# A change to a kernel

A Trainium2 kernel in raw Bass. Each change is traced through the code before it is run; then its result is given, and at the end why.

## The inputs

The reference program's inputs, by name, type and shape:

~~~text
x: float32 [2, 1024, 256]
cond_1024: float32 [2, 256]
L0_attn_Wq: float32 [256, 256]
L0_attn_Wk: float32 [256, 256]
L0_attn_Wv: float32 [256, 256]
L0_attn_conv_q: float32 [256, 4]
L0_attn_conv_k: float32 [256, 4]
L0_attn_conv_v: float32 [256, 4]
L0_attn_Wb: float32 [256, 4]
L0_attn_fir_s: float32 [256, 3]
L0_attn_fir_m: float32 [256, 15]
L0_attn_fir_l: float32 [256, 64]
L0_attn_gW1: float32 [5376, 512]
L0_attn_gb1: float32 [512]
L0_attn_gW2: float32 [512, 20]
L0_attn_gb2: float32 [20]
L0_attn_log_tau: float32 [4]
L0_attn_eps_logit: float32 [4, 5]
L0_attn_norm_w: float32 [64]
L0_attn_Wo: float32 [256, 256]
L0_cond2_W: float32 [256, 512]
L0_cond2_b: float32 [256]
L0_cond2_alpha: float32 [256]
L0_ffn_gate_w: float32 [8, 256]
L0_ffn_gate_b: float32 [8]
L0_ffn_w1: float32 [8, 1024, 256]
L0_ffn_b1: float32 [8, 1024]
L0_ffn_w2: float32 [8, 256, 1024]
L0_ffn_b2: float32 [8, 256]
~~~

## The kernel

This version passes the check below. Parts that the changes do not touch are left out, as marked.

~~~python
from collections import namedtuple
from contextlib import ExitStack
import math
import numpy as np
import concourse.bass as bass
from concourse import mybir
F32 = mybir.dt.float32
ALU = mybir.AluOpType
ACT = mybir.ActivationFunctionType
AX = mybir.AxisListType
P = 128
B, T, D = 2, 1024, 256
C = D // P
J = C * B
H, DV = 4, 64
NP = 5
NS = 4
SUB = 4
DT = 0.001
PER_DT = float(np.float32(1) / np.float32(DT))
KQ = 4
FIR = (3, 15, 64)
FPAD = max(FIR)
CH = 64
CHUNKS = T // CH
HF = 512
E, EH = 8, 1024
N = 512
SEG = 128
# ... lines 30 to 35 stand in the diff
def keep_clock(nc, m, bank, times):
    for _ in range(times):
        nc.tensor.matmul(bank[:, 0:P], m.eye[:], m.ones[:], start=True, stop=True)
class Shared:
    pass
def load_and_spike(nc, d, m):
    PARTS = 2
    TU = T // PARTS
    SU = TU * SUB
    UNITS = PARTS * J
    RING = J
    HALF = float(1.5 * 2 ** 23)
    I16 = mybir.dt.int16
    with ExitStack() as own:
        sb = lambda n, s, t=F32: own.enter_context(nc.sbuf_tensor("spike_" + n, s, t))
        sem = lambda n: m.early.enter_context(nc.semaphore("spike_" + n))
        v0 = sb("v0", [P, J])
        v_start = sb("v_start", [P, J])
        rate1 = [m.mix.w1h[:, i] for i in range(2)]
        rate4 = [sb(f"rate4_{i}", [P, TU]) for i in range(2)]
        rate = [sb(f"rate{i}", [P, SU]) for i in range(RING)]
        line = [sb(f"line{i}", [P, SUB, TU]) for i in range(2)]
        volt = [sb(f"volt{i}", [P, SU]) for i in range(RING)]
        count = [sb(f"count{i}", [P, 2 + SU], I16) for i in range(RING)]
        over = [sb(f"over{i}", [P, 2 + SU], I16) for i in range(RING)]
        spikes = [sb(f"spikes{i}", [P, SU], I16) for i in range(RING)]
        outside = sb("outside", [P, SU], mybir.dt.bfloat16)
        bad = sb("bad", [P, 2 * UNITS])
        low = sb("low", [P, 1])
        mid = sb("mid", [P, 1])
        mid_up = sb("mid_up", [P, 1])
        found = own.enter_context(nc.sbuf_tensor("found", [P, 2], F32))
        found_int = own.enter_context(nc.sbuf_tensor("found_int", [1, 1], mybir.dt.int32))
        exact_v = sb("exact", [P, 5, J])
        pick = sb("pick", [P, 2 * P])
        W_TILES = NS * NP * H * DV // P
        W_CHUNK = 5
        CHUNKS = W_TILES // W_CHUNK
        wbuf = sb("wbuf", [P, 2, W_CHUNK, HF])
        w_bank = own.enter_context(nc.psum_tensor("w_bank", [P, HF], F32))
        bad_sum = own.enter_context(nc.psum_tensor("bad_sum", [P, 2 * UNITS], F32))
        (v_in, pick_in, next_in, edge_set, w_used, started, rated, rated4, spread, summed, lined, rounded,
         counted, scanned2, flagged, recounted, corrected, scanned3, checked, spiked, joined,
         exact) = map(sem, (
             "v_in", "pick_in", "next_in", "edge_set", "w_used", "started", "rated", "rated4", "spread", "summed",
             "lined", "rounded", "counted", "scanned2", "flagged", "recounted", "corrected", "scanned3", "checked",
             "spiked", "joined", "exact"))
        w_in = [sem(f"gate_w_in{i}") for i in range(2)]
        x_in = [sem(f"x_in{j}") for j in range(J)]
        m.done_with = [*x_in, v_in, pick_in, next_in, edge_set, w_used, started, rated, rated4, spread, summed, lined, rounded, counted, scanned2,
                       flagged, recounted, corrected, scanned3, checked, spiked, joined, exact, *w_in]
        w_stat = d.gW1[D:, :].rearrange("(k p) n -> p k n", p=P)
        x_of = lambda u: m.xT[:, u % J, u // J * TU:(u // J + 1) * TU]
        block = own.enter_context(nc.Block())
        @block.sync
        def _(sp):
            for c in range(C):
                sp.dma_start(v0[:, c * B:(c + 1) * B], d.condT[c * P:(c + 1) * P]).then_inc(v_in, 16)
            for j in range(J):
                c, b = divmod(j, B)
                sp.dma_start(m.xT[:, j, :], d.xT[c * P:(c + 1) * P, b]).then_inc(x_in[j], 16)
            sp.dma_start(pick[:], d.c_pick).then_inc(pick_in, 16)
            for ch in range(CHUNKS):
                if ch >= 2:
                    sp.wait_ge(w_used, ch - 1)
                sp.dma_start(wbuf[:, ch % 2], w_stat[:, ch * W_CHUNK:(ch + 1) * W_CHUNK, :]).then_inc(w_in[ch % 2], 16)
            for i, (a, cw) in enumerate(((d.Wq, d.conv_q), (d.Wk, d.conv_k), (d.Wv, d.conv_v))):
                sp.dma_start(m.w_qkv[:, i], a.rearrange("(c p) n -> p c n", p=P)).then_inc(next_in, 16)
                sp.dma_start(m.w_conv[:, i], cw.rearrange("(c p) n -> p c n", p=P)).then_inc(next_in, 16)
            sp.dma_start(m.w_beta, d.Wb.rearrange("(c p) n -> p c n", p=P)).then_inc(next_in, 16)
            sp.dma_start(m.heads, d.c_heads).then_inc(next_in, 16)
            sp.wait_ge(next_in, 8 * 16)
        @block.gpsimd
        def _(pool):
            for i in range(RING):
                nc.gpsimd.memset(count[i][:, 0:2], 0.0).then_inc(edge_set, 1)
                nc.gpsimd.memset(over[i][:, 0:2], 0.0).then_inc(edge_set, 1)
            nc.gpsimd.memset(low[:], -(1.0 - 2.0 ** -24)).then_inc(edge_set, 1)
            nc.gpsimd.memset(mid[:], -0.5).then_inc(edge_set, 1)
            nc.gpsimd.memset(mid_up[:], -0.5 + 2.0 ** -24).then_inc(edge_set, 1)
            pool.wait_ge(edge_set, 2 * RING + 3)
        @block.scalar
        def _(act):
# ... lines 119 to 143 left out
            def emit(u):
                part, j = divmod(u, J)
                act.wait_ge(corrected, u + 1)
                nc.scalar.activation(m.hs[:, j, part * TU:(part + 1) * TU],
# ... lines 148 to 175 left out
        def _(pe):
            pe.wait_ge(pick_in, 16)
            for ch in range(CHUNKS):
                pe.wait_ge(w_in[ch % 2], 16 * (ch // 2 + 1))
                for i in range(W_CHUNK):
                    pair, a = divmod(ch * W_CHUNK + i, NS // 2)
                    at = P - 64 * a - pair
                    last = nc.tensor.matmul(w_bank[:], pick[:, at:at + P], wbuf[:, ch % 2, i, :],
                                            start=(ch == 0 and i == 0), stop=(ch == CHUNKS - 1 and i == W_CHUNK - 1))
# ... lines 185 to 188 left out
        def _(dve):
# ... lines 190 to 193 left out
            def lines(u):
                part, j = divmod(u, J)
# ... lines 196 to 200 left out
                if part:
# ... lines 202 to 277 left out
def project(nc, d, m):
    with ExitStack() as own:
        sb = lambda n, s: own.enter_context(nc.sbuf_tensor("proj_" + n, s, F32))
        sem = lambda n: m.middle.enter_context(nc.semaphore("proj_" + n))
# ... lines 282 to 287 left out
        spread = m.mix.w1h[:].rearrange("p c n -> p (c n)").rearrange("p (g n) -> p g n", n=P)
# ... lines 289 to 358 left out
                            pe.wait_ge(unit_ready, again(g) + 1)
                        nc.tensor.matmul(room(g)[:], spread[:, g % GROUPS, :], rn[which][:], start=True,
                                         stop=True).then_inc(spread_psum, 1)
        @block.gpsimd
        def _(pool):
            nc.gpsimd.memset(pre[:, :, 0:KQ - 1], 0.0).then_inc(padded, 1)
            nc.gpsimd.memset(m.v[:, :, 0:FPAD], 0.0).then_inc(padded, 1)
            pool.wait_ge(padded, 2)
        @block.scalar
        def _(act):
            def silu(u):
                i, j = UNITS[u]
                act.wait_ge(conv_ready, u + 1)
                nc.scalar.activation(dst[i](j), y[:, u % 2, :], ACT.Silu).then_inc(silu_ready, 1)
                if u < NORMED:
                    if u >= 2:
                        act.wait_ge(sum_ready, u // 2)
                    act.wait_ge(silu_ready, u + 1)
                    nc.scalar.activation(sq[:, u % 2, :], dst[i](j), ACT.Square).then_inc(sq_ready, 1)
            act.wait_ge(padded, 1)
            for u, (i, j) in enumerate(UNITS):
                c = j // B
                act.wait_ge(proj_ready, u + 1)
                if u >= 2:
                    act.wait_ge(conv_ready, u - 1)
                nc.scalar.copy(pre[:, u % 2, KQ - 1:], pj[u % 2][:]).then_inc(pre_ready, 1)
                if u >= TAPS_FROM:
                    act.wait_ge(pre_ready, u + 1)
                    act.wait_ge(silu_ready, u - 1)
                    nc.scalar.activation(y[:, u % 2, :], pre[:, u % 2, 0:T], ACT.Copy, scale=wc[:, i, c, 0:1]).then_inc(tap_ready, 1)
                if u:
                    silu(u - 1)
                if u in ROOT_AT:
                    which = ROOT_AT.index(u)
                    act.wait_ge(sum_ready, 2 * which + 2)
                    if which:
                        act.wait_ge(rn_ready, 1)
                    nc.scalar.activation(nrm[:], ps[which][:], ACT.Sqrt, bias=m.eps6[:]).then_inc(root_ready, 1)
                if u == 7:
                    act.wait_ge(beta_psum, len(BETA_AT))
                    by_head = pb[0][:, 0:B * TILES * H].rearrange("p (b i c e) -> p i c b e", b=B, i=TILES, c=C)
                    for e in range(2):
                        for half in range(2):
                            to = m.beta[e * DV:(e + 1) * DV].rearrange("p (i h) (c b) -> p i h c b", h=2, b=B)
                            nc.scalar.activation(to[:, :, half], by_head[half * DV:(half + 1) * DV, :, :, :, e],
                                                 ACT.Sigmoid).then_inc(beta_ready, 1)
            silu(len(UNITS) - 1)
            act.wait_ge(silu_ready, len(UNITS))
        @block.vector
        def _(dve):
            dve.wait_ge(padded, 1)
            for u, (i, j) in enumerate(UNITS):
                c = j // B
                out = y[:, u % 2, :]
                dve.wait_ge(pre_ready, u + 1)
                if u < TAPS_FROM:
                    if u >= 2:
                        dve.wait_ge(silu_ready, u - 1)
                    nc.vector.tensor_scalar(out, pre[:, u % 2, 0:T], wc[:, i, c, 0:1], None, ALU.mult).then_inc(first_tap, 1)
                    dve.wait_ge(first_tap, u + 1)
                else:
                    dve.wait_ge(tap_ready, u + 1 - TAPS_FROM)
                for k in range(1, KQ):
                    if k > 1:
                        dve.wait_ge(conv_step, (KQ - 2) * u + k - 1)
                    nc.vector.scalar_tensor_tensor(out, pre[:, u % 2, k:k + T], wc[:, i, c, k:k + 1], out,
                                                   ALU.mult, ALU.add).then_inc(conv_step if k < KQ - 1 else conv_ready, 1)
                if u in ROOT_AT:
                    which = ROOT_AT.index(u)
                    dve.wait_ge(root_ready, which + 1)
                    nc.vector.reciprocal(rn[which][:], nrm[:]).then_inc(rn_ready, 1)
                if u in SPREAD_AT:
                    for g in range(*SPREAD_AT[u]):
                        which, at = divmod(g, GROUPS)
                        dve.wait_ge(spread_psum, g + 1)
                        x = LENGTHS[which][:, at // HALVES, at % HALVES * N:(at % HALVES + 1) * N]
                        nc.vector.tensor_tensor(x, x, room(g)[:], ALU.mult).then_inc(unit_ready, 1)
            dve.wait_ge(unit_ready, 2 * GROUPS)
def fir(nc, d, m):
    TILES = B * T // P
# ... lines 439 to 454 stand in the diff
            [own.enter_context(nc.psum_tensor(f"fir_{n}_bank{i}", [P, N], F32)) for i in range(2)] for n in "vyzs")
        (taps_in, cleared, v_psum, vt_ready, short_step, short_ready, y_psum, y_ready, z_psum, z_ready, s_psum,
         s_ready, v_path) = map(sem, (
             "taps_in", "cleared", "v_psum", "vt_ready", "short_step", "short_ready", "y_psum", "y_ready", "z_psum",
             "z_ready", "s_psum", "s_ready", "v_path"))
        band_in = [sem(f"band_in{i}") for i in range(RING)]
        m.done_in_fir = [taps_in, cleared, v_psum, vt_ready, short_step, short_ready, y_psum, y_ready, z_psum, z_ready,
                         s_psum, s_ready, v_path, *band_in]
        short = m.xT
        V_BANKS = WINDOWS // 2
        S_BANKS = TILES // 2
        LONG_AT = (2, 1)
        block = own.enter_context(nc.Block())
        @block.sync
        def _(sp):
            sp.dma_start(taps[:], d.fir_s.rearrange("(c p) n -> p c n", p=P)).then_inc(taps_in, 16)
# ... lines 471 to 486 stand in the diff
                nc.gpsimd.tensor_copy(m.path[:, b * T // P:(b + 1) * T // P, NP - 1, :],
                                      vt[:, b * CHUNKS:(b + 1) * CHUNKS, :].rearrange(
                                          "p (i h) v -> p i h v", h=2)[:, :, 1]).then_inc(v_path, 1)
            pool.wait_ge(v_path, B)
        @block.tensor
        def _(pe):
            for i in range(V_BANKS):
                if i >= 2:
                    pe.wait_ge(vt_ready, i - 1)
                for w in range(2 * i, 2 * i + 2):
                    b, t0 = w // CHUNKS, w % CHUNKS * CH
                    for c in range(C):
                        at = w % 2 * D + c * P
                        last = nc.tensor.transpose(v_bank[i % 2][:, at:at + P], m.v[:, c * B + b, t0:t0 + P], m.eye[:])
# ... lines 501 to 514 stand in the diff
                pe.wait_ge(y_ready, n + 1)
                if n >= 2:
                    pe.wait_ge(z_ready, 4 * (n - 1))
                for r in range(PER):
                    last = nc.tensor.transpose(z_bank[n % 2][:, r * P:(r + 1) * P], y[n % 2][:, r * P:(r + 1) * P],
                                               m.eye[:])
                last.then_inc(z_psum, 1)
            def short_turned(i):
                pe.wait_ge(short_ready, J)
                if i >= 2:
                    pe.wait_ge(s_ready, i - 1)
                for a in range(2 * i, 2 * i + 2):
                    b, t0 = divmod(a * P, T)
                    for c in range(C):
                        at = a % 2 * D + c * P
                        last = nc.tensor.transpose(s_bank[i % 2][:, at:at + P], short[:, c * B + b, t0:t0 + P], m.eye[:])
                last.then_inc(s_psum, 1)
            for n in range(STEPS + 1):
                if n < STEPS:
                    filtered(n)
                if n:
                    turned(n - 1)
                if n >= STEPS - S_BANKS and n < STEPS:
                    short_turned(n - STEPS + S_BANKS)
        @block.scalar
        def _(act):
            for i in range(V_BANKS):
                act.wait_ge(v_psum, i + 1)
                nc.scalar.copy(vt[:, 2 * i:2 * i + 2, :].rearrange("p w v -> p (w v)"),
                               v_bank[i % 2][:]).then_inc(vt_ready, 1)
            def short_out(i):
                act.wait_ge(s_psum, i + 1)
                nc.scalar.copy(m.path[:, 2 * i:2 * i + 2, 0, :],
                               s_bank[i % 2][:].rearrange("p (a v) -> p a v", v=D)).then_inc(s_ready, 1)
            for n in range(STEPS):
                act.wait_ge(y_psum, n + 1)
                if n >= 2:
                    act.wait_ge(z_psum, n - 1)
                nc.scalar.copy(y[n % 2], y_bank[n % 2][:]).then_inc(y_ready, 1)
                if n >= STEPS - S_BANKS:
                    short_out(n - STEPS + S_BANKS)
            act.wait_ge(s_ready, S_BANKS)
        @block.vector
        def _(dve):
            dve.wait_ge(taps_in, 16)
            for j in range(J):
                out = short[:, j, :]
                nc.vector.tensor_scalar(out, m.v[:, j, FPAD - S_TAPS + 1:FPAD - S_TAPS + 1 + T], taps[:, j // B, 0:1], None,
                                        ALU.mult).then_inc(short_step, 1)
            for k in range(1, S_TAPS):
                off = FPAD - S_TAPS + 1 + k
                for j in range(J):
                    out = short[:, j, :]
                    dve.wait_ge(short_step, (k - 1) * J + j + 1)
                    nc.vector.scalar_tensor_tensor(out, m.v[:, j, off:off + T], taps[:, j // B, k:k + 1], out, ALU.mult,
                                                   ALU.add).then_inc(short_step if k < S_TAPS - 1 else short_ready, 1)
            dve.wait_ge(short_ready, J)
            for n in range(STEPS):
                dve.wait_ge(z_psum, n + 1)
                for f in range(2):
                    for half in range(2):
                        to = m.path[half * CH:(half + 1) * CH, :, LONG_AT[f], n * STEP:(n + 1) * STEP]
                        z = z_bank[n % 2][f * CH:(f + 1) * CH].rearrange("p (r q i h) -> p i r q h", r=PER, q=G, h=2)
                        nc.vector.tensor_copy(to.rearrange("p i (r q) -> p i r q", q=G),
                                              z[:, :, :, :, half]).then_inc(z_ready, 1)
            dve.wait_ge(z_ready, 4 * STEPS)
def attend(nc, d, m):
    g = m.mix
    PH = NP * H
    HALF = CHUNKS // 2
    CJ = HALF * J
    BLK = CH // 2
    PER = N // BLK
    with ExitStack() as own:
        sb = lambda n, s: own.enter_context(nc.sbuf_tensor("delta_" + n, s, F32))
        sem = lambda n: m.whole.enter_context(nc.semaphore("delta_" + n))
        upto = sb("upto", [P, CH])
        raw = [sb(f"raw{h}", [P, 2, CJ, BLK]) for h in range(2)]
        diag, off = ([x[:, i] for x in raw] for i in range(2))
        below = g.w1h[:].rearrange("p c n -> p (c n)").rearrange("p (i q) -> p i q", q=BLK)
# ... lines 595 to 603 left out
        tt = m.xT[:].rearrange("p j t -> p (j t)").rearrange("p (x i) -> p x i", i=CH)
        loc, kt, rest, us, state = ([sb(f"{n}{i}", [P, J, CH]) for i in range(2)]
                                    for n in ("loc", "kt", "rest", "us", "state"))
        bank = lambda n: own.enter_context(nc.psum_tensor("delta_" + n, [P, N], F32))
        wide = lambda x: x[:, 0:J * CH].rearrange("p (j t) -> p j t", j=J)
# ... lines 609 to 611 left out
        (upto_in, cleared, raw_psum, diag_ready, turned_ready, raw_ready, moved, scaled, set_, grown_ready, inv_ready, inv_scaled, tt_ready,
         top_ready, mid_psum, mid_ready, low_psum, low_ready, k_psum, kt_ready, l_psum, loc_ready, r_psum, rest_ready,
         u_psum, us_ready, s_psum, state_ready, o_psum, o_ready) = map(sem, (
             "upto_in", "cleared", "raw_psum", "diag", "turned", "raw_ready", "moved", "scaled", "set", "grown", "inv", "inv_scaled",
             "tt", "top", "mid_psum", "mid", "low_psum", "low", "k_psum", "kt", "l_psum", "loc", "r_psum", "rest",
             "u_psum", "us", "s_psum", "state", "o_psum", "o"))
        hd = lambda e: slice(e * CH, (e + 1) * CH)
        blk = lambda e, x: slice(e * CH + x * BLK, e * CH + (x + 1) * BLK)
# ... lines 620 to 637 left out
        def _(pool):
            for e in range(2):
                nc.gpsimd.memset(tt[blk(e, 1), :, 0:BLK], 0.0).then_inc(cleared, 1)
            pool.wait_ge(cleared, 2)
            nc.gpsimd.memset(g.st[:], 0.0).then_inc(g.st_set, 1)
            pool.wait_ge(g.st_set, 1)
            nc.gpsimd.memset(g.st[:, :, 31:32], 1.0).then_inc(g.st_set, 1)
# ... lines 645 to 651 left out
        def _(pe):
            now = lambda n: slice(n * CH, (n + 1) * CH)
            def raws(h):
                def product(to, use, row, col):
                    for x in range(PER):
                        n, j = divmod(use * PER + x, J)
                        for e in range(2):
                            side = lambda b: m.k[hd(e), j, n * CH + b * BLK:n * CH + (b + 1) * BLK]
# ... lines 660 to 702 left out
            def turned_k(n):
                if n:
                    pe.wait_ge(kt_ready, n)
                by_pair(k_bank, lambda e, j: m.k[hd(e), j, now(n)], lambda e, j: m.eye[hd(e), hd(e)], True, k_psum)
            def local(n):
                if n:
                    pe.wait_ge(loc_ready, n)
                by_pair(l_bank, lambda e, j: m.k[hd(e), j, now(n)], lambda e, j: m.q[hd(e), j, now(n)], True, l_psum)
# ... lines 711 to 718 left out
            def rest_k(n):
                pe.wait_ge(state_ready, n)
                by_pair(r_bank, lambda e, j: m.k[hd(e), j, now(n)], lambda e, j: state[n % 2][hd(e), j, :], False, r_psum)
# ... lines 722 to 726 left out
            def output_state(n):
                if n:
                    pe.wait_ge(o_ready, 2 * n)
                    by_pair(o_bank, lambda e, j: m.q[hd(e), j, now(n)], lambda e, j: state[n % 2][hd(e), j, :], True, None)
# ... lines 731 to 742 left out
            pe.wait_ge(cleared, 2)
# ... lines 744 to 766 left out
        def _(act):
            def raw_out(h):
                for g in range(RAWS):
                    now = slice(g * PER, (g + 1) * PER)
                    act.wait_ge(raw_psum, 2 * (h * RAWS + g) + 1)
                    nc.scalar.copy(diag[h][:, now, :].rearrange("p x t -> p (x t)"), p_bank[0][:]).then_inc(diag_ready, 1)
                    act.wait_ge(raw_psum, 2 * (h * RAWS + g) + 2)
                    for e in range(2):
                        nc.scalar.copy(off[h][blk(e, 0), now, :].rearrange("p x t -> p (x t)"),
# ... lines 776 to 791 left out
            def tt_out(h):
                act.wait_ge(turned_ready, h + 1)
                if h == 0:
                    act.wait_ge(cleared, 2)
# ... lines 796 to 843 left out
        def _(dve):
# ... lines 845 to 885 left out
            def local(n):
                dve.wait_ge(l_psum, n + 1)
                nc.vector.tensor_tensor(loc[n % 2][:], l_bank, upto[:].unsqueeze(1).broadcast_to([P, J, CH]),
                                        ALU.mult).then_inc(loc_ready, 1)
            def sums(a):
                at = lambda x: g.st[:, a, x:x + EARLY * H]
# ... lines 892 to 943 left out
def mix_room(nc, m, life):
    g = Shared()
    PH = NP * H
    sb = lambda n, s: life.enter_context(nc.sbuf_tensor("mix_" + n, s, F32))
    sem = lambda n: m.whole.enter_context(nc.semaphore("mix_" + n))
    g.st = sb("st", [P, B * T // P, P])
# ... lines 950 to 955 left out
    m.mix = g
def mix(nc, d, m):
# ... lines 958 to 960 left out
    g = m.mix
# ... lines 962 to 964 left out
    with ExitStack() as own:
        sb = lambda n, s: own.enter_context(nc.sbuf_tensor("mix_" + n, s, F32))
        sem = lambda n: m.whole.enter_context(nc.semaphore("mix_" + n))
# ... lines 968 to 1035 left out
        def _(act):
            def square(a):
                if a >= 2:
                    act.wait_ge(s.sq_sums, a - 1)
                now = late(a)
                nc.scalar.activation(sq[:, a % 2, now.start:], path(a)[:, now.start:], ACT.Square).then_inc(s.sq_ready, 1)
# ... lines 1042 to 1050 left out
            def norm(n):
                act.wait_ge(s.sq_sums, TILES * (n + 1))
                st = g.st[:, n * TILES:(n + 1) * TILES]
                nc.scalar.activation(st[:, :, 96:96 + PH], st[:, :, 32:32 + PH], ACT.Sqrt,
# ... lines 1055 to 1118 left out
        def _(pe):
            def hidden(n):
                b, t0 = where(n)
                pe.wait_ge(s.norm_ready, n + 1)
                for k in range(TILES):
                    last = nc.tensor.transpose(st_bank[:, k * P:(k + 1) * P], g.st[:, n * TILES + k, :], m.eye[:])
# ... lines 1125 to 1144 left out
            def project(x):
                a0, a1 = PARTS[x]
                n, cols = a0 // TILES, slice(a0 % TILES * P, ((a1 - 1) % TILES + 1) * P)
# ... lines 1148 to 1211 left out
        def _(dve):
            def sums(a):
                now = late(a)
                at = lambda x: g.st[:, a, x:x + PH].rearrange("q (p h) -> q p h", h=H)[:, now.start:]
                x = path(a)[:, now.start:].rearrange("q p (h v) -> q p h v", v=DV)
# ... lines 1217 to 1219 left out
                nc.vector.tensor_reduce(at(32), sq[:, a % 2, now.start:].rearrange("q p (h v) -> q p h v", v=DV), AX.X,
# ... lines 1221 to 1284 left out
            def residual(x):
                a0, a1 = PARTS[x]
                b, t0 = divmod(a0 * P, T)
                cols = slice(a0 % TILES * P, ((a1 - 1) % TILES + 1) * P)
# ... lines 1289 to 1334 left out
    g.before = sb("moe_before", [P, P])
# ... lines 1336 to 1342 left out
def tokens_of(x, a, c):
    b, t0 = divmod(a * P, T)
    off = x.shape[2] - T
    return x[:, c * B + b, off + t0:off + t0 + P]
def recur(nc, d, m):
# ... lines 1348 to 1353 left out
    with ExitStack() as own:
        sb = lambda n, s: own.enter_context(nc.sbuf_tensor("recur_" + n, s, F32))
        sem = lambda n: m.whole.enter_context(nc.semaphore("recur_" + n))
# ... lines 1357 to 1367 left out
        one = sb("one_step", [P, 3, J])
# ... lines 1369 to 1375 left out
        RING = 4
# ... lines 1377 to 1525 left out
        def _(dve):
# ... lines 1527 to 1541 left out
            def solve(u):
                b, t0, c = unit(u)
                r = u % UNITS
                first = 0.0 if t0 == 0 else change[:, r - C, N - 1:N]
# ... lines 1546 to 1549 left out
                nc.vector.tensor_tensor_scan(change[:, r, :], j_bank[u % RING][:], rest[:, r, :], first,
# ... lines 1551 to 1592 left out
def experts(nc, d, m, out):
# ... lines 1594 to 1596 left out
    with ExitStack() as own:
        sb = lambda n, s: own.enter_context(nc.sbuf_tensor("moe_" + n, s, F32))
        sem = lambda n: m.whole.enter_context(nc.semaphore("moe_" + n))
# ... lines 1600 to 1603 left out
        b1, order, before, edges, ids = small.b1, small.order, small.before, small.edges, small.ids
# ... lines 1605 to 1610 left out
        same = sb("same", [P, E, 1 + TILES])
        more = free_z[:, TILES * P:TILES * P + E * TOK // HALF].rearrange("p (e n) -> p e n", e=E)
        nblk = sb("nblk", [P, 1 + E])
        first = sb("first", [P, E])
# ... lines 1615 to 1639 left out
        names = ("zeros", "rows_out", "cleared", "r", "count_psum", "slots_ready", "slot_psum",
# ... lines 1641 to 1649 left out
        side = lambda x: slice(x * HALF, (x + 1) * HALF)
# ... lines 1651 to 1659 left out
        def _(pool):
            for x in (*xin, *zin):
                nc.gpsimd.memset(x[:], 0.0).then_inc(s.cleared, 1)
            pool.wait_ge(s.cleared, 4)
# ... lines 1664 to 1705 left out
        def _(pe):
# ... lines 1707 to 1740 left out
            def hidden(g, e):
                pe.wait_ge(s.xt_ready, g + 1)
                pe.wait_ge(s.w1_copied if g else s.w1_first, g if g else 1)
                for n in range(EH // N):
                    cols = slice(n * N, (n + 1) * N)
# ... lines 1746 to 1809 left out
        def _(dve):
# ... lines 1811 to 1841 left out
            nc.vector.tensor_tensor_scan(first[:], nblk[:, 0:E], nblk[:, 0:E], 0.0, ALU.add, ALU.bypass).then_inc(s.r, 1)
            n += 3
            dve.wait_ge(s.r, n)
            nc.vector.scalar_tensor_tensor(place[:], wide(first), float(HALF), by_tile, ALU.mult,
# ... lines 1846 to 1867 left out
            for part in (slice(0, TILES // 2), slice(TILES // 2, TILES)):
                nc.vector.tensor_tensor(on_line[:, part], at_line[:, part].unsqueeze(2).broadcast_to([P, TILES // 2, P]),
                                        line[:].unsqueeze(1).broadcast_to([P, TILES // 2, P]),
                                        ALU.is_equal).then_inc(s.slots_ready, 1)
            nc.vector.tensor_tensor(upto[:], first[:].unsqueeze(1).broadcast_to([P, 2 * BLOCKS, E]),
# ... lines 1873 to 1878 left out
            nc.vector.tensor_copy(eid_i[:], eid[0:1, :]).then_inc(s.eid_ready, 1)
            dve.wait_ge(s.slot_psum, 1)
            nc.vector.tensor_scalar(empty[:], x_bank[:, BLOCKS:2 * BLOCKS], float(-2 * TOK), float(2 * TOK), ALU.mult,
                                    ALU.add).then_inc(s.r, 1)
            dve.wait_ge(s.r, n + 13)
            nc.vector.tensor_tensor(empty[:], empty[:], x_bank[:, 0:BLOCKS], ALU.add).then_inc(s.r, 1)
            dve.wait_ge(s.r, n + 14)
            nc.vector.tensor_copy(slot_token[:], empty[:]).then_inc(s.tokens_ready, 1)
            dve.wait_ge(s.eid_ready, 1)
            def copy_w2(g):
                if g >= BLOCKS:
                    return
                if g >= 2:
                    dve.wait_ge(s.y_psum, g - 1)
                e = dve.value_load(eid_i[0:1, 2 * g + 1:2 * g + 2], min_val=0, max_val=E - 1)
                nc.vector.tensor_copy(w2_copy[:, g % 2], w2[:, bass.ds(e, 1)].rearrange("p o k n -> p (o k) n")).then_inc(s.w2_copied, 1)
            def x_out(g):
                dve.wait_ge(s.x_psum, g + 1)
                if g >= 2:
                    dve.wait_ge(s.hid_psum, 2 * (g - 1))
                nc.vector.tensor_copy(xt[g % 2][:], x_bank[:].rearrange("p (c t) -> p c t", c=C)).then_inc(s.xt_ready, 1)
            def hid_out(g):
                for n in range(2):
                    dve.wait_ge(s.hid_psum, g * 2 + (n + 1))
                    if g:
                        dve.wait_ge(s.ht_psum, 2 * (g - 1) + n + 1)
                    nc.vector.tensor_copy(hid[:, n * N:(n + 1) * N], hid_bank[n][:]).then_inc(s.hid_ready, 1)
            def y_out(g):
                e = [dve.value_load(eid_i[0:1, 2 * g + x:2 * g + x + 1], min_val=0, max_val=E - 1) for x in range(2)]
                dve.wait_ge(z_in[g % 2], (g // 2 + 1) * 16)
                if g >= 2:
                    dve.wait_ge(y_done[g % 2], g // 2 * 16)
                for x in range(2):
                    nc.vector.tensor_tensor(y[g % 2][side(x)], zin[g % 2][side(x)],
                                            b2[side(x), bass.ds(e[x], 1), :].rearrange("p o n -> p (o n)"),
                                            ALU.add).then_inc(s.z_used, 1)
                dve.wait_ge(s.z_used, 2 * (g + 1))
                dve.wait_ge(s.y_psum, g + 1)
                nc.vector.tensor_tensor(y[g % 2][:], y[g % 2][:], y_bank[:], ALU.add).then_inc(s.y_ready, 1)
            dve.wait_ge(m.w2_in, 16 * (E - W2_AHEAD))
            dve.wait_ge(s.rows_out, 16 * TILES)
            x_out(0)
            copy_w2(0)
            hid_out(0)
            copy_w2(1)
            x_out(1)
            x_out(2)
            for g in range(1, BLOCKS):
                hid_out(g)
                y_out(g - 1)
                if g + 2 < BLOCKS:
                    x_out(g + 2)
                copy_w2(g + 1)
            y_out(BLOCKS - 1)
def constants():
    eye = np.eye(P, dtype=np.float32)
    i = np.arange(P)
    row, col = i[:, None], i[None, :]
    upto = -(row[:, 0:1] % CH <= col[0:1, 0:CH]).astype(np.float32)
    pick = np.zeros((P, 2 * P), np.float32)
    pick[0:DV, P] = 1
    pick[DV:P, P + 32] = 1
    heads = np.zeros((P, 2, 32), np.float32)
    spread = np.zeros((P, 2 * J, P), np.float32)
    for e in range(2):
        mine = slice(e * DV, (e + 1) * DV)
        for r in range(2):
            heads[mine, r, 2 * r + e] = 1
        for g in range(2 * J):
            spread[g % 4 * 32 + 2 * (g // 4) + e, g, mine] = 1
    return {"c_eye": eye, "c_pick": pick, "c_heads": heads, "c_spread": spread, "c_upto": upto,
            "c_before": (row < col).astype(np.float32),
            "c_edges": np.tile(HALF * np.arange(B * T // HALF, dtype=np.float32), (P, 1)),
            "c_ids": np.tile(np.arange(2 * BLOCKS, dtype=np.float32), (P, 1)),
            "c_starts": np.tile(P * np.arange(BLOCKS + 1, dtype=np.float32), (P, 1)),
            "c_line": np.tile(np.arange(P, dtype=np.float32), (P, 1)),
            "c_tokens": (P * np.arange(B * T // P, dtype=np.float32)[None, :] + np.arange(P)[:, None]).astype(np.float32),
            "c_order": np.tile(np.arange(E, 0, -1, dtype=np.float32), (P, 1))}
def bands(taps):
    k = taps.shape[1]
# ... lines 1959 to 1964 stand in the diff
        def sb(name, shape, life=ctx):
            return life.enter_context(nc.sbuf_tensor(name, shape, F32))
        m = Shared()
        m.whole = ctx
        m.early = ctx.enter_context(ExitStack())
        m.middle = ctx.enter_context(ExitStack())
        m.eye = sb("eye", [P, P])
        m.ones = sb("ones", [P, P])
        m.eps6 = sb("eps6", [P, 1])
        m.eps5 = sb("eps5", [P, 1])
        m.tiny = sb("tiny", [P, 1])
        m.xT = sb("xT", [P, J, T])
        m.hs = sb("hs", [P, J, T])
        m.w1h = sb("w1h", [P, C, HF])
        m.wg = m.w1h[:].rearrange("p c n -> p (c n)")[:, 0:C * D].rearrange("p (k n) -> p k n", n=D)
        m.bias_g = sb("bias_g", [P, C])
        m.alpha = sb("alpha", [P, C])
        m.h_start = sb("h_start", [P, C, B])
        m.z_rows = nc.dram_tensor("z_rows", (B * T, D), F32).ap()
        consts_in = ctx.enter_context(nc.semaphore("consts_in"))
        with ExitStack() as attn:
            m.w1s = sb("w1s", [P, HF], attn)
            mix_room(nc, m, attn)
            room = m.mix.st[:].rearrange("p a n -> p (a n)")
            at = lambda start, *shape: (room[:, start:start + math.prod(shape)], start + math.prod(shape))
            m.w_qkv, end = at(0, 3, C, D)
            m.w_conv, end = at(end, 3, C, KQ)
            m.w_beta, end = at(end, C, H)
            m.heads, end = at(end, 2, 32)
            m.w_qkv = m.w_qkv.rearrange("p (i c n) -> p i c n", i=3, c=C)
            m.w_conv = m.w_conv.rearrange("p (i c n) -> p i c n", i=3, c=C)
            m.w_beta = m.w_beta.rearrange("p (c n) -> p c n", c=C)
            m.heads = m.heads.rearrange("p (r n) -> p r n", r=2)
            with nc.Block() as block:
                @block.sync
                def _(sp):
                    sp.dma_start(m.eye[:], d.c_eye).then_inc(consts_in, 16)
                    sp.wait_ge(consts_in, 16)
                @block.vector
                def _(dve):
                    nc.vector.memset(m.ones[:], 1.0)
                    nc.vector.memset(m.eps6[:], 1e-6)
                    nc.vector.memset(m.eps5[:], 1e-5)
                    nc.vector.memset(m.tiny[:], 1e-30)
            load_and_spike(nc, d, m)
            m.path = sb("path", [P, B * T // P, NP, D], attn)
            m.v = m.path[:].rearrange("p a n v -> p (a n v)")[:, 0:J * (FPAD + T)].rearrange("p (j t) -> p j t", j=J)
            with ExitStack() as delta:
                m.q = sb("q", [P, J, T], delta)
                m.k = sb("k", [P, J, T], delta)
                m.beta = sb("beta", [P, CHUNKS, J], delta)
                project(nc, d, m)
                m.early.close()
                fir(nc, d, m)
                attend(nc, d, m)
            mix(nc, d, m)
        m.middle.close()
        m.h = sb("h", [P, J, 1 + T])
        m.w1 = sb("w1", [P, E, C, EH])
        m.w2 = sb("w2", [P, E, EH // P, D])
        m.b2 = sb("b2", [P, E, D])
        m.logits = sb("logits", [P, B * T // P, E])
        m.moe = expert_constants(sb)
        m.h_rows = nc.dram_tensor("h_rows", (B * T, D), F32).ap()
        recur(nc, d, m)
        experts(nc, d, m, out)
_ATTN = ["Wq", "Wk", "Wv", "conv_q", "conv_k", "conv_v", "Wb", "fir_s", "fir_m", "fir_l", "gW1", "gb1", "gW2",
         "gb2", "log_tau", "eps_logit", "norm_w", "Wo"]
def kernel(**inputs):
    import numpy as _np
    import concourse.bacc as _bacc
    from concourse import mybir as _mybir
# ... lines 2037 to 2044 stand in the diff
    lay["bg"] = a["L0_cond2_b"].reshape(C, P).T
    lay["alpha"] = a["L0_cond2_alpha"].reshape(C, P).T
    lay["gate_wT"] = a["L0_ffn_gate_w"].T
    lay["gate_b"] = a["L0_ffn_gate_b"]
    lay["w1T"] = a["L0_ffn_w1"].transpose(0, 2, 1)
    lay["b1"] = a["L0_ffn_b1"].reshape(E, EH // P, P).transpose(2, 0, 1)
    lay["w2T"] = a["L0_ffn_w2"].transpose(0, 2, 1)
    lay["b2"] = a["L0_ffn_b2"]
    lay.update(constants())
    nc = _bacc.Bacc("TRN2", target_bir_lowering=False, num_devices=1)
    arrays, ins = {}, {}
    for name, v in lay.items():
        v = _np.ascontiguousarray(v)
        arrays[f"in_{name}"] = v
        ins[name] = nc.dram_tensor(f"in_{name}", v.shape, _mybir.dt.from_np(v.dtype), kind="ExternalInput").ap()
    out = nc.dram_tensor("out_0", (B, T, D), _mybir.dt.float32, kind="ExternalOutput").ap()
    layer_kernel(nc, ins, out)
    return _run(nc, [arrays], core_ids=[0]).results[0]["out_0"]
~~~

## The check

Each version is built for the chip and then run in the instruction-level simulator with its race detector on. The run must end, and the outputs must be finite and agree with the reference within bounds. A version can fail by a data race, a semaphore race, a deadlock, NaN or inf, wrong values, a read of memory that it has not written, or a refusal by the build. The simulator fills memory that was never written with NaN and refuses most reads of bytes that still belong to an earlier tile.

## Change 1, to the kernel above

~~~diff
--- before.py
+++ after.py
@@ -30,6 +30,7 @@
 HALF = P // 2
 BLOCKS = (B * T // HALF + E) // 2
 W2_AHEAD = 2
+FIR_STEP = N // P * 4
 BAND_M = CH - FIR[1] + 1
 EARLY = 3
 EARLY_TILES = 12
@@ -439,16 +440,17 @@
     WINDOWS = B * CHUNKS
     G = 4
     PER = N // P
-    STEP = PER * G
+    STEP = FIR_STEP
     STEPS = D // STEP
+    PART = CH // 2
     RING = 3
     S_TAPS = FIR[0]
     with ExitStack() as own:
         sb = lambda n, s: own.enter_context(nc.sbuf_tensor("fir_" + n, s, F32))
         sem = lambda n: m.middle.enter_context(nc.semaphore("fir_" + n))
         vt = sb("vt", [P, WINDOWS, D])
-        band = [sb(f"band{i}", [P, 2, STEP, CH]) for i in range(RING - 1)]
-        band.append(m.mix.st[:].rearrange("p a n -> p (a n)").rearrange("p (f c i) -> p f c i", f=2, i=CH))
+        band = [sb(f"band{i}", [P, 2, 2, STEP, PART]) for i in range(RING - 1)]
+        band.append(m.mix.st[:].rearrange("p a n -> p (a n)").rearrange("p (f h c i) -> p f h c i", f=2, h=2, i=PART))
         y = [m.mix.w1h[:, i] for i in range(2)]
         taps = sb("taps", [P, C, S_TAPS])
         v_bank, y_bank, z_bank, s_bank = (
@@ -471,16 +473,19 @@
             for s in range(STEPS):
                 i = s % RING
                 if s < RING:
-                    sp.wait_ge(cleared, s + 1)
+                    sp.wait_ge(cleared, 3 * (s + 1))
                 else:
                     sp.wait_ge(y_psum, s - RING + 1)
-                now = slice(s * STEP, (s + 1) * STEP)
-                sp.dma_start(band[i][:, 0], d.band_l[:, now, :]).then_inc(band_in[i], 16)
-                sp.dma_start(band[i][BAND_M:, 1], d.band_m[:, now, :]).then_inc(band_in[i], 16)
+                for h in range(2):
+                    sp.dma_start(band[i][h * PART:P - PART + h * PART, 0, h], d.band_l[s, h]).then_inc(band_in[i], 16)
+                for h in range(2):
+                    sp.dma_start(band[i][BAND_M + h * PART:P - PART + h * PART, 1, h], d.band_m[s, h]).then_inc(band_in[i], 16)
         @block.gpsimd
         def _(pool):
             for i in range(RING):
                 nc.gpsimd.memset(band[i][:, 1], 0.0).then_inc(cleared, 1)
+                nc.gpsimd.memset(band[i][P - PART:, 0, 0], 0.0).then_inc(cleared, 1)
+                nc.gpsimd.memset(band[i][0:PART, 0, 1], 0.0).then_inc(cleared, 1)
             pool.wait_ge(vt_ready, V_BANKS)
             pool.wait_ge(short_ready, J)
             for b in range(B):
@@ -501,14 +506,14 @@
                 last.then_inc(v_psum, 1)
             pe.wait_ge(vt_ready, V_BANKS)
             def filtered(n):
-                pe.wait_ge(band_in[n % RING], 32 * (n // RING + 1))
+                pe.wait_ge(band_in[n % RING], 64 * (n // RING + 1))
                 if n >= 2:
                     pe.wait_ge(y_ready, n - 1)
                 for r in range(PER):
                     for q in range(G):
                         ch = r * G + q
                         last = nc.tensor.matmul(y_bank[n % 2][q * 32:(q + 1) * 32, r * P:(r + 1) * P],
-                                                vt[:, :, n * STEP + ch], band[n % RING][:, :, ch, :],
+                                                vt[:, :, n * STEP + ch], band[n % RING][:, :, :, ch, :],
                                                 start=(r == 0), stop=True, skip_group_check=True)
                 last.then_inc(y_psum, 1)
             def turned(n):
@@ -1959,6 +1964,10 @@
     at = np.arange(P)[:, None] - CH - np.arange(CH)[None, :] + k - 1
     inside = (at >= 0) & (at < k)
     return np.where(inside, taps[:, np.clip(at, 0, k - 1)], np.float32(0)).transpose(1, 0, 2)
+def by_half(band, first):
+    part = CH // 2
+    halves = np.stack([band[first + h * part:P - part + h * part, :, h * part:(h + 1) * part] for h in range(2)])
+    return halves.reshape(2, halves.shape[1], -1, FIR_STEP, part).transpose(2, 0, 1, 3, 4)
 def layer_kernel(nc, ins, out):
     d = namedtuple("Inputs", ins)(**ins)
     with ExitStack() as ctx:
@@ -2037,8 +2046,8 @@
     from concourse.bass_utils import run_bass_kernel_spmd as _run
     a = {k: _np.asarray(v) for k, v in inputs.items()}
     lay = {k: a["L0_attn_" + k] for k in _ATTN}
-    lay["band_m"] = bands(lay.pop("fir_m"))[BAND_M:]
-    lay["band_l"] = bands(lay.pop("fir_l"))
+    lay["band_m"] = by_half(bands(lay.pop("fir_m")), BAND_M)
+    lay["band_l"] = by_half(bands(lay.pop("fir_l")), 0)
     lay["xT"] = a["x"].transpose(2, 0, 1)
     lay["condT"] = a["cond_1024"].T
     lay["wgT"] = a["L0_cond2_W"].T
~~~

### Trace

1. The diff, hunk by hunk.
- `FIR_STEP = N // P * 4` = 16, a new constant.
- `fir`: `STEP = FIR_STEP` (16 as before), `PART` = 32. `band0` and `band1` go from [128, 2, 16, 64] to [128, 2, 2, 16, 32]. The third slot views `m.mix.st` as `p f h c i`.
- Sync block: the wait on `cleared` becomes `3 * (s + 1)`. Four DMAs per step instead of two, onto partition sub-ranges, all on `band_in[i]`.
- Pool block: two more memsets per slot, on `band[i][96:, 0, 0]` and `band[i][0:32, 0, 1]`, both on `cleared`.
- PE: the wait on `band_in` becomes `64 * (n // RING + 1)`. The moving operand becomes `band[..][:, :, :, ch, :]`.
- Host: `by_half` is new and lays out `band_m` and `band_l`.

2. Sizes. A slot holds 2·2·16·32 = 2048 fp32 per partition, equal to the old 2·16·64. `g.st` is [P, 16, 128] = 2048, and with f=2, h=2, i=32 the rearrange infers c = 2048/128 = 16 = STEP. No space grows. STEPS = 256/16 = 16.

3. Host shapes. `bands` returns [128, 256, 64] as (row p, channel, column i).
- `band_l`, first = 0: h=0 takes rows 0:96, columns 0:32. h=1 takes rows 32:128, columns 32:64. Both have 96 rows, so the stack is [2, 96, 256, 32]. The reshape gives [2, 96, 16, 16, 32], the transpose (2,0,1,3,4) gives [16, 2, 96, 16, 32].
- `d.band_l[s, h]` is [96, 16, 32]. The destination `band[i][h*32:96+h*32, 0, h]` is [96, 16, 32] on the same rows.
- `band_m`, first = BAND_M = 64 − 15 + 1 = 50: rows 50:96 and 82:128, 46 each. The destination `BAND_M + h*PART : P - PART + h*PART` is 50:96 and 82:128, which agrees.
- Channel index: the reshape splits 256 as (s, c) with channel = 16s + c, matching the old `slice(s*STEP, (s+1)*STEP)` and `vt[:, :, n * STEP + ch]`.

4. Do the dropped rows hold only zeros? `at = p - 64 - i + k - 1`, nonzero for 0 ≤ at < k.
- Long, k=64: at = p − i − 1, so i+1 ≤ p ≤ i+64. Columns 0..31 use rows 1..95, inside 0:96. Columns 32..63 use rows 33..127, inside 32:128.
- Middle, k=15: at = p − i − 50, so i+50 ≤ p ≤ i+64. Columns 0..31 use rows 50..95, exactly 50:96. Columns 32..63 use rows 82..127, exactly 82:128.
No tap is lost.

5. Is every byte the matmul reads written first? It reads all 128 partitions, both f, both h.
- f=1: `memset(band[i][:, 1], 0.0)` covers all of it.
- f=0, h=0: rows 0:96 by DMA, rows 96:128 by the second memset.
- f=0, h=1: rows 0:32 by the third memset, rows 32:128 by DMA.
Coverage is complete for all three slots. Later DMAs into a slot touch only the same rows, so the zeros last through s = 15. The fir code printed has no other writer of `m.mix.st` inside the block; the memset of `g.st` sits in `attend`, a later block.

6. Column order of the product. The old operand was [128, f 2, i 64], 128 columns in the order f·64 + i. The new one is [128, f 2, h 2, i 32], with element steps 1024, 512 and 1, order f·64 + h·32 + i. The old column index is h·32 + i, so `y_bank` columns keep their meaning, and `z_bank[..][f * CH:(f + 1) * CH]` still selects filter f. The count 128 equals the output width `r * P:(r + 1) * P`. The start address is element ch·32, 4-byte aligned. All later steps stay inside the 2048-element row and under the 16-bit limit. The Trainium skill, SBUF — State Buffer, describes an operand as a start address with step and count pairs in a 4-D layout and partitions from dim 0; three free dims fit that.

7. Legality of the new memsets and DMAs. The GpSimd memsets write SBUF, starting at partitions 96 and 0, 32 partitions each, [32, 16, 32] contiguous 512 elements. The DMAs are plain fp32 copies from the SP queue with partitions in dim 0 and one 2 KiB run per partition. Starts are 0, 32, 50, 82; the partition on the SBUF side comes from dim 0 only, which holds. Descriptor counts are below a hundred per DMA.

8. `cleared`. Pool increments it nine times: 1–3 for slot 0, 4–6 for slot 1, 7–9 for slot 2. SP waits 3, 6, 9 at s = 0, 1, 2. Can value 3 be met while a memset of slot 0 is unfinished? All nine increments come from one engine. The Trainium skill, PSUM — Partial Sum Buffer, states the GpSimd queue is strict FIFO and that engine-attached increments fire on completion; a Pool instruction completes only when all eight cores are done, and each core takes instructions in order. Slot 1's first memset spans all 128 partitions, so it cannot complete before every core has finished its share of slot 0's three. The same holds at 6, and 9 is the total. The three memsets of one slot write disjoint bytes (f=1; f=0,h=0; f=0,h=1) and read nothing, so no wait is needed between them.

9. Memsets against DMAs and PE. The f=1 DMAs overwrite memset bytes, ordered by `sp.wait_ge(cleared, 3 * (s + 1))`. PE reads the zero rows after `band_in`, whose DMAs were issued after that wait, so the zeros precede the first matmul through the chain Pool, SP, DMA, PE.

10. `band_in`. Four DMAs × 16 = 64 per use of a slot.
- n=0: slot 0, wait 64. n=1, n=2: slots 1, 2, wait 64.
- n=7: slot 1, third use (s = 1, 4, 7), wait 192.
- n=15: slot 0, sixth use, wait 64·6 = 384, the total issued on it.
Can a later group fill an earlier count? The group of s=3 is issued after `sp.wait_ge(y_psum, 1)`, which follows `filtered(0)` and so its wait for 64. Only one group is in flight per semaphore, and each wait is for its full sum. The four DMAs of a group write disjoint (f, h) regions. The Trainium skill, DMA: Bandwidth & Descriptors, says the full 16 arrives whatever the engine count, so 96 rows (16 engines) and 46 rows (2 engines) both deliver 16. Overwriting a slot waits for `y_psum` ≥ s − 2, the last matmul of `filtered(s-3)`, and matmuls complete in order.

11. Deadlock. The nine memsets precede Pool's first wait, so `cleared` reaches 9 unconditionally. SP's last wait is `y_psum` ≥ 13 of 16. No wait was removed. The clearing of `m.done_in_fir` is in lines left out; the list is unchanged.

12. Weighing. Values, coverage, counts and ordering all close. The riskiest new access is the matmul's read of the zero rows `band[i][96:, 0, 0]` and `band[i][0:32, 0, 1]`, closed by `sp.wait_ge(cleared, 3 * (s + 1))` followed by `pe.wait_ge(band_in[n % RING], 64 * (n // RING + 1))`. A small residual risk is a builder limit on the three-free-dim moving operand. The forecast is a pass.

Verdict before the run: it passes the check (chance of passing: 88 in 100).

### Result

The version failed with a data race.

~~~text
RaceCondition: Serialization hazard (Pool instruction with Q7 core 6 writing SBUF partitions 96-111 then Pool instruction with Q7 core 0 writing SBUF partitions 96-111): the earlier instruction is Pool instruction #18 and engine Pool is only synchronized with Pool instructions through #17 when the current instruction issues; two Q7 cores both reading, or both writing, the same 16 SBUF partitions at the same time can corrupt data and hang the Pool engine (seen on trn2 hardware). Make the Pool engine wait for the earlier instruction's completion before it issues the current one.
Earlier instruction:
I-1198 :  PL Memset out=[dt.float32@fir_band0_set+1024:[[2048, 128], [1, 1024]]] mode=Const constant=0  update:S[fir_cleared]++1
Current instruction:
I-1199 :  PL Memset out=[dt.float32@fir_band0_set+196608:[[2048, 32], [1, 512]]] mode=Const constant=0  update:S[fir_cleared]++1
~~~

## Trying a fix

The message names Pool instruction #18, I-1198, the memset of `band[i][:, 1]` for i = 0: 128 partitions, offset 1024, so core 6 writes partitions 96-111. I-1199 is the added memset of `band[i][P - PART:, 0, 0]`: offset 196608 = 96 · 2048, 32 partitions. Cores count from the operand's start partition, so core 0 takes 96-111. Pool is synchronized only through #17. Disjoint bytes do not help. The memset at 96 also meets the next slot's full memset and, after the last slot, the full-height `tensor_copy` into `m.path`. A repair can put a wait or an explicit drain around each memset at 96, or remove the changed core mapping. One full-height memset per slot does the latter, supplies both zero corners, and needs `cleared` at s + 1.

~~~diff
--- before.py
+++ after.py
@@ -474,5 +474,5 @@
                 i = s % RING
                 if s < RING:
-                    sp.wait_ge(cleared, 3 * (s + 1))
+                    sp.wait_ge(cleared, s + 1)
                 else:
                     sp.wait_ge(y_psum, s - RING + 1)
@@ -484,7 +484,5 @@
         def _(pool):
             for i in range(RING):
-                nc.gpsimd.memset(band[i][:, 1], 0.0).then_inc(cleared, 1)
-                nc.gpsimd.memset(band[i][P - PART:, 0, 0], 0.0).then_inc(cleared, 1)
-                nc.gpsimd.memset(band[i][0:PART, 0, 1], 0.0).then_inc(cleared, 1)
+                nc.gpsimd.memset(band[i][:], 0.0).then_inc(cleared, 1)
             pool.wait_ge(vt_ready, V_BANKS)
             pool.wait_ge(short_ready, J)
~~~

Each slot memset starts at partition 0 and spans 128 partitions, so a core always meets its own 16 partitions, in the following copies too. All 2048 elements are zeroed before the DMAs, which wait for count s + 1; three increments match the three waits. The new overlap with the f=0 DMAs has the same ordering as f=1. No space is added. A limit on the matmul's three free dimensions, hidden until now, remains a small risk. Chance of passing: 92 in 100.

The patched version passed the check.

The run confirms that one whole-slot memset with `cleared` at s + 1 passes, and that the matmul's new operand builds; the patched version was not run on a chip. The patch cures the fault by removing the shifted start. It gives up the corner memsets: bytes of f=0 that DMAs overwrite are zeroed first. Zeroing the corners on another engine, such as Vector, would also remove the shifted Pool start; that was not run. No other printed place needs mending.

## Why change 1 failed

The rule that decides, from the message: two different Q7 cores must not both read, or both write, the same 16 SBUF partitions in Pool instructions that no wait on the earlier one's completion separates. Before the change the slot memsets all spanned 128 partitions, so each partition kept one core. The Trainium skill, GPSIMD Engine Reference, says consecutive Pool instructions are no barrier between cores. On a chip, whether the two cores meet depends on timing; the failing version was not run on one.

The trace in hindsight. Step 8 went wrong: "The three memsets of one slot write disjoint bytes (f=1; f=0,h=0; f=0,h=1) and read nothing, so no wait is needed between them." It assumed that byte overlap is the only hazard between Pool neighbours. The "strict FIFO" argument before it concerns only the counts of `cleared`; it goes by each core's own order and holds, but it does not order two different cores. Step 7 noted the memsets "starting at partitions 96 and 0" and closed them on legality, without asking which core serves those partitions.

The printed code gave a sign: in `attend`, the memsets on `tt[blk(e, 1), :, 0:BLK]` (partitions 32:64 and 96:128) are followed by `pool.wait_ge(cleared, 2)` before the full-width memset of `g.st`, a different tensor.

The shapes, band rows and semaphore counts of steps 2 to 6, 10 and 11 recount correctly. Step 12's claim that ordering closes is false for the same reason: it ranked the matmul read as riskiest and missed this pair; the patched version passes with that read unchanged. The trace named no second fault.

To carry over. In raw Bass, when a change puts two Pool compute instructions that both write SBUF, or both read it, with different start partitions near each other, check whether their partition ranges overlap, even where the bytes are disjoint, and look for a wait on the earlier one's completion, including across loop trips.
